# A change to a kernel

A Trainium2 kernel in raw Bass. Each change is traced through the code before it is run; then its result is given, and at the end why.

## The inputs

From the reference program:

~~~python
kernel_name = 'mk_xattn_ffn_d1_seqx_r4_57e658'
~~~

The reference program's inputs, by name, type and shape:

~~~text
x: float32 [4, 512, 256]
ctx_1024: float32 [4, 1601, 256]
L0_xattn_Wq: float32 [256, 256]
L0_xattn_bq: float32 [256]
L0_xattn_Wk: float32 [256, 256]
L0_xattn_bk: float32 [256]
L0_xattn_Wv: float32 [256, 256]
L0_xattn_bv: float32 [256]
L0_xattn_Wo: float32 [256, 256]
L0_xattn_bo: float32 [256]
L0_ffn_gate_w: float32 [8, 256]
L0_ffn_w_up: float32 [8, 768, 256]
L0_ffn_w_down: float32 [8, 256, 384]
L0_ffn_sg_gate: float32 [384, 256]
L0_ffn_sg_up: float32 [384, 256]
L0_ffn_sg_down: float32 [256, 384]
~~~

## The kernel

This version passes the check below. Parts that the changes do not touch are left out, as marked.

~~~python
from contextlib import ExitStack
import concourse.bass as bass
from concourse import mybir
P = 128
F32 = mybir.dt.float32
F32R = mybir.dt.float32r
BF16 = mybir.dt.bfloat16
I32 = mybir.dt.int32
ALU = mybir.AluOpType
ACT = mybir.ActivationFunctionType
AX = mybir.AxisListType
NUM_HEADS = 16
# ... lines 13 to 15 left out
DMA = 16
def build(nc, x, ctxT, wqT, bq, wkT, bk, wvT, bv, woT, bo, gwT, wupT, wdnT, sgT, suT, sdT, out):
    B, S, D = x.shape
    H = NUM_HEADS
    DK = D // H
    HG = P // 32
    NG = H // HG
    HH = P // DK
    C = D // P
    QT = S // P
    N = B * S
    T = N // P
    E = gwT.shape[1]
    HALF = sgT.shape[1]
    M = HALF // P
    TOP_K = 2
    NT = (TOP_K * N + E * (P - 1)) // P
    NT += 1 - NT % 2
    assert M == B - 1
    NJ = TOP_K * T
    NCOL = 2
    NX = 4
    WHO = 2 * TOP_K
# ... lines 39 to 48 stand in the diff
        def sem(name):
            return ctx.enter_context(nc.semaphore(name))
        xn_d = nc.dram_tensor("normed_rows", (N + P, D + WHO), F32, kind="Internal").ap()
        acc = [nc.dram_tensor(f"sum_rows{i}", (N + P, D), F32, kind="Internal").ap() for i in range(2)]
        A = ctx.enter_context(nc.psum_tensor("set_a", [P, 4, 512], F32))
        Bk = ctx.enter_context(nc.psum_tensor("set_b", [P, 4, 512], F32))
        pv_bank = Bk[:, 3, :]
        xs_all = sb("x_res", [P, T, D])
        with nc.sbuf_tensor("w_down", [P, M, E * D], F32) as wdn:
            pass
        wdn_lo = sb("w_down_lo", [P, M, E * D], F32R)
        wsg = sb("w_sg", [P, C, HALF])
        wsu = sb("w_su", [P, C, HALF])
        wsd = sb("w_sd", [P, M, D])
        gw = sb("gate_w", [P, C, E])
        ident = sb("ident", [P, P])
        identb = sb("identb", [P, P], BF16)
        maskb = sb("maskb", [P, P], BF16)
# ... lines 67 to 75 left out
        mean = sb("mean", [P, T])
        rstd = sb("rstd", [P, T])
        std = sb("std", [P, T])
        credit = sb("credit", [P, 2])
        KB = 256
# ... lines 81 to 86 stand in the diff
            pass
        moe = sb("moe", [P, MOE])
        e_xT_hi = sb("e_xT_hi", [P, 2, C, P], F32R)
        e_xT_lo = sb("e_xT_lo", [P, 2, C, P], F32R)
        e_x = sb("e_x", [P, NX, D + WHO])
        e_w = sb("e_w", [P, 2, TOP_K])
        with nc.sbuf_tensor("ahead_of_router", [P, 24 * KB], F32) as ahead:
            with nc.sbuf_tensor("router", [P, 24 * KB], F32) as router:
                pass
        ROUTER = 24 * KB
        wup_hi = sb("wup_hi", [P, C, E * 2 * HALF], F32R)
        with nc.sbuf_tensor("wup", [P, C, E * 2 * HALF], F32) as wup:
            pass
        wup_lo = sb("wup_lo", [P, C, E * 2 * HALF], F32R)
        wdn_hi = sb("w_down_hi", [P, M, E * D], F32R)
        region, size, used = [attention], [REGION], [0]
        def part(words):
            lo = used[0]
            used[0] += words
            assert used[0] <= size[0], used[0] / KB
            return region[0][:, lo:lo + words]
        def parts_of(tensor, words):
            region[0], size[0], used[0] = tensor, words, 0
        xnT = part(C * N).rearrange("p (c n) -> p c n", c=C)
        cT = part(C * N).rearrange("p (c n) -> p c n", c=C)
# ... lines 112 to 126 stand in the diff
        attnT = part(C * S).rearrange("p (c n) -> p c n", c=C)
        cV = part(C * S).rearrange("p (c n) -> p c n", c=C)
        wq = part(C * D).rearrange("p (c n) -> p c n", c=C)
        wk = part(C * D).rearrange("p (c n) -> p c n", c=C)
        wv = part(C * D).rearrange("p (c n) -> p c n", c=C)
        wo = part(C * D).rearrange("p (c n) -> p c n", c=C)
        bv_bc = part(D)
        bo_bc = part(D)
        rc = part(QT * H).rearrange("p (k h) -> p k h", k=QT)
        bqc = part(2)
        bkc = part(2)
        zeros = part(D + WHO)
        xs = [attn, attnT.rearrange("p c (k d) -> p (c k) d", d=D)]
        parts_of(moe, MOE)
        xn2 = part(T * D).rearrange("p (t d) -> p t d", t=T)
        xn2T = part(C * N).rearrange("p (c n) -> p c n", c=C)
        sg = part(M * S).rearrange("p (m n) -> p m n", m=M)
# ... lines 144 to 178 left out
        at_tile = part(NJ * NCOL * NT // 2).bitcast(BF16).rearrange("p (j c t) -> p j c t", j=NJ, c=NCOL)
        ld_x = [sem(f"ld_x{b}") for b in range(B)]
        ld_k, ld_q, ld_ctx, ld_v, ld_o, ld_cv, ld_moe, ld_up = (sem(n) for n in
            ("ld_k", "ld_q", "ld_ctx", "ld_v", "ld_o", "ld_cv", "ld_moe", "ld_up"))
        consts, pads, fills, pad_rows = sem("consts"), sem("pads"), sem("fills"), sem("pad_rows")
# ... lines 184 to 191 stand in the diff
        bo_added = sem("bo_added")
        pv_full, pv_free = sem("pv_full"), sem("pv_free")
        a_full, a_free, b_full, b_free = sem("a_full"), sem("a_free"), sem("b_full"), sem("b_free")
        p_masked, rc_ready, pool_turns = sem("p_masked"), sem("rc_ready"), sem("pool_turns")
        lt_full, lt_read, lg_read, logits_full, route, d_ready, ex_ready, sel_ready = (sem(n) for n in
            ("lt_full", "lt_read", "lg_read", "logits_full", "route", "d_ready", "ex_ready", "sel_ready"))
        rank_full, rank_read = sem("rank_full"), sem("rank_read")
        rconsts, experts_known = sem("rconsts"), sem("experts_known")
        hot_built, hot_full, lists_ready = sem("hot_built"), sem("hot_full"), sem("lists_ready")
        s_up, s_sg, s_h, s_y, s_yfree = (sem(n) for n in ("s_up", "s_sg", "s_h", "s_y", "s_yfree"))
        e_in = [sem(f"e_in{i}") for i in range(NX)]
        added = [sem("added0"), sem("added1")]
        dn_hi, dn_lo, e_hThi = sem("dn_hi"), sem("dn_lo"), sem("e_hThi")
        hot_read, ld_dn = sem("hot_read"), sem("ld_dn")
        y_in = [[sem(f"y_in{i}_{c}") for c in range(B)] for i in range(2)]
        y_added = sem("y_added")
        who_ready, who_stored, e_w2, e_wr = sem("who_ready"), sem("who_stored"), sem("e_w2"), sem("e_wr")
        up_hi, up_lo, wts_ready, e_xhi = (sem(n) for n in ("up_hi", "up_lo", "wts_ready", "e_xhi"))
# ... lines 210 to 236 stand in the diff
        B_ATT = B_GRP0 + B_SLOT
        B_PER = NG * B_SLOT + NA
# ... lines 239 to 245 stand in the diff
            return bank_set[:, n % 2 * 2:n % 2 * 2 + 2, :]
        SPLITS = 8
        EARLY = 4
        def piece(w, i):
            cut = C * E * 2 * HALF // SPLITS
            return w[:].rearrange("p c n -> p (c n)")[:, i * cut:(i + 1) * cut]
        def down_piece(w, i):
            return w[:, i // 2, i % 2 * E * D // 2:(i % 2 + 1) * E * D // 2]
        block = ctx.enter_context(nc.Block())
        @block.sync
        def _(sp):
            x_t = x.rearrange("b (k p) d -> b p k d", p=P)
            def load_x(b):
                sp.dma_start(xs_all[:, b * QT:(b + 1) * QT, :], x_t[b]).then_inc(ld_x[b], DMA)
            def load_ctx(b, done):
                sp.dma_start(cT[:, :, b * S:(b + 1) * S],
                             ctxT[b].rearrange("(c p) n -> p c n", p=P)[:, :, 0:S]).then_inc(done, DMA)
            load_x(0)
            sp.dma_start(wk, wkT.rearrange("(c p) n -> p c n", p=P)).then_inc(ld_k, DMA)
            load_ctx(0, ld_k)
            sp.dma_start(wq, wqT.rearrange("(c p) n -> p c n", p=P)).then_inc(ld_q, DMA)
            sp.dma_start(bqc, bq).then_inc(ld_q, DMA)
            sp.dma_start(bkc, bk).then_inc(ld_q, DMA)
            load_x(1)
            sp.dma_start(wv, wvT.rearrange("(c p) n -> p c n", p=P)).then_inc(ld_v, DMA)
            sp.dma_start(bv_bc, bv.partition_broadcast(P)).then_inc(ld_v, DMA)
            for b in range(2, B):
                load_x(b)
            for b in range(1, B):
                load_ctx(b, ld_ctx)
# ... lines 276 to 294 stand in the diff
            stack(2, 1)
            stack(3, 1)
            def batch(b, final):
                n_b = B_ATT + b * B_PER
                if not final:
                    sp.wait_ge(a_full, A_PRO + b * A_PER - 1)
                    sp.dma_start(cV, ctxT[bass.ds(b + 1, 1)].rearrange("o (c p) n -> p (o c) n", p=P)[:, :, 0:S]
                                 ).then_inc(ld_cv, DMA)
                if not final:
                    stack(0, 2 * b + 2)
                max_rows(2, n_b + MAX_AT)
                if not final:
                    sp.wait_ge(b_full, n_b + B_SLOT)
                    stack(1, 2 * b + 2)
                max_rows(3, n_b + B_SLOT + MAX_AT)
                if final:
                    for w, w_dram in ((wsg, sgT), (wsu, suT), (wsd, sdT), (gw, gwT)):
                        sp.dma_start(w[:], w_dram.rearrange("(c p) n -> p c n", p=P)).then_inc(ld_moe, DMA)
                    for rows in acc:
# ... lines 314 to 316 left out
                else:
                    stack(2, 2 * b + 3)
                    max_rows(0, n_b + 2 * B_SLOT + MAX_AT)
                    sp.wait_ge(b_full, n_b + 3 * B_SLOT)
# ... lines 321 to 324 left out
            sp.wait_ge(fills, 3)
            sp.dma_start(xn_d[N:N + P, :], zeros).then_inc(pad_rows, DMA)
# ... lines 327 to 332 left out
            for b in range(B - 1):
                sp.wait_ge(xs_ready, B + b + 1)
                sp.dma_start(rows_of(xn_d, b), xn2[:, b * QT:(b + 1) * QT, :]).then_inc(xn_stored, DMA)
            sp.wait_ge(a_free, A_ALL)
            sp.wait_ge(pad_rows, DMA)
            sp.wait_ge(acc_zeroed, 2 * DMA)
            for c in range(C):
                sp.dma_start(wup[:, c, :], wupT[c * P:(c + 1) * P]).then_inc(ld_up, DMA)
            sp.wait_ge(who_ready, TOP_K)
            sp.dma_start(xn_d[0:N, D:D + WHO].rearrange("(t p) i -> p t i", p=P), who).then_inc(who_stored, DMA)
            sp.wait_ge(e_up, NT)
            for i in (1, 0):
                sp.wait_ge(added[i], DMA * SUMS[i][NT])
                for b in range(B):
                    sp.dma_start(y_sum[i][:, b * QT:(b + 1) * QT, :], rows_of(acc[i], b)).then_inc(y_in[i][b], DMA)
            sp.wait_ge(stored, DMA * 2 * B)
        @block.gpsimd
        def _(pool):
            g = nc.gpsimd
            g.memset(ident[:], 0.0).then_inc(pads, 1)
            pool.wait_ge(pads, 1)
            g.affine_select(out=ident[:], in_=ident[:], compare_op=ALU.not_equal, fill=1.0, base=0,
                            pattern=[[-1, P]], channel_multiplier=1).then_inc(consts, 1)
            g.memset(identb[:], 0.0).then_inc(pads, 1)
            g.memset(maskb[:], 0.0).then_inc(pads, 1)
            g.memset(beforeb[:], 0.0).then_inc(pads, 1)
            g.memset(onesb[:], 1.0).then_inc(pads, 1)
            pool.wait_ge(pads, 5)
            g.affine_select(out=identb[:], in_=identb[:], compare_op=ALU.not_equal, fill=1.0, base=0,
                            pattern=[[-1, P]], channel_multiplier=1).then_inc(consts, 1)
            g.affine_select(out=maskb[:], in_=maskb[:], compare_op=ALU.is_ge, fill=MASKED, base=0,
                            pattern=[[-1, P]], channel_multiplier=1).then_inc(consts, 1)
# ... lines 365 to 371 stand in the diff
            g.memset(credit[:, 0:1], 0.0).then_inc(s_yfree, 1)
            g.memset(credit[:, 1:2], 0.0).then_inc(e_yr, 1)
            pool.wait_ge(ld_o, DMA * 2)
            pool.wait_ge(xs_ready, B)
            g.tensor_tensor(xs_all[:], xs_all[:],
                            bo_bc.rearrange("p (o d) -> p o d", o=1).to_broadcast([P, T, D]),
                            ALU.add).then_inc(bo_added, 1)
# ... lines 379 to 399 stand in the diff
                    g.affine_select(out=diag, in_=diag, compare_op=ALU.is_ge, fill=0.0, base=0,
                                    pattern=[[0, HG], [1, P]], channel_multiplier=-1).then_inc(p_masked, 1)
            mask_group(B_GRP0)
            with pool.Fori(0, B - 1) as b:
                for s in range(NG):
                    mask_group(B_ATT + b * B_PER + s * B_SLOT, split={0: 2 * b + 2, 2: 2 * b + 3}.get(s))
            for s in range(NG - 1):
                mask_group(B_ATT + (B - 1) * B_PER + s * B_SLOT, last=s == NG - 2)
            pool.wait_ge(a_free, A_ALL)
# ... lines 409 to 420 left out
            def count(dst, pattern, base, per_partition):
# ... lines 422 to 445 left out
            for t in range(NX, NX + 2):
                pool_turn(e_wr, t - NX + 1)
                rows_in_tile(t)
            for t in range(NT):
                if t + NX + 2 < NT:
                    pool_turn(e_wr, t + 3)
# ... lines 452 to 454 left out
        def _(pe):
            mm, tr = nc.tensor.matmul, nc.tensor.transpose
            def ln_transposes(b):
                pe.wait_ge(xs_ready, b + 1)
                for c in range(C):
                    for j in range(QT):
                        last = tr(Bk[:, 2 * LN_PAIR[b] + c, j * P:(j + 1) * P],
                                  xs[b % 2][:, j, c * P:(c + 1) * P], ident[:])
# ... lines 463 to 494 stand in the diff
                    pe.wait_ge(pv_free, count)
# ... lines 496 to 502 stand in the diff
                if tiles[0] == 0:
                    pe.wait_ge(a_free, n - 1)
                    if src is cV:
                        pe.wait_ge(ld_cv, DMA * b)
                for k in tiles:
                    for c in range(C):
                        last = mm(pair(A, par)[:, k // 2, (k % 2) * D:(k % 2 + 1) * D],
                                  src[:, c, k * P:(k + 1) * P], wv[:, c, :], start=c == 0, stop=c == C - 1)
                if tiles[-1] == QT - 1:
                    last.then_inc(a_full, 1)
            def project(par, a, half, b):
                w, src = ((wq, xnT), (wk, cT))[a]
                for c in range(C):
                    last = mm(pair(A, par)[:, a, :], w[:, c, half * P:(half + 1) * P],
                              src[:, c, bass.ds(b * S, S)], start=c == 0, stop=c == C - 1)
                return last
            pe.wait_ge(ld_k, 2 * DMA)
            for half in range(2):
                project(half, 1, half, 0)
            pe.wait_ge(consts, 1)
            ln_transposes(0)
            pe.wait_ge(b_free, 1)
            pe.wait_ge(ld_q, 3 * DMA)
            for half in range(2):
# ... lines 527 to 533 stand in the diff
                rowmax_scores(0, j, 3 + j, 3 + j)
            maxima(MAX_0, B + 2, 1, first=True)
            ln_transposes(1)
            pe.wait_ge(b_free, MAX_0 + 1)
            ln_transposes(2)
            pe.wait_ge(b_free, LN_JOB[1] + 1)
# ... lines 540 to 542 left out
            def slot(g, count, n_b, par_b, rows=None, projection=None, wait_rows=None,
                     pv=True):
                at = 0
                if projection:
                    projection(*rows)
# ... lines 548 to 550 left out
                for kind, j in SLOT:
                    if kind == "R" and rows:
                        rowmax_scores((g + 1) % NG, j, rows[0] + at + j, rows[1] + at + j)
                    elif kind == "PV" and pv:
# ... lines 555 to 561 stand in the diff
                        maxima(n_b + MAX_AT, par_b + MAX_AT, count + 2)
            pe.wait_ge(b_free, B_GRP0)
            slot(0, 0, B_GRP0, B_GRP0, (3 + A_GRP, 3 + A_GRP), wait_rows=(rows_in[1], DMA * 12), pv=False)
            pe.wait_ge(a_free, A_PRO)
            def ln2_transposes(b):
                pe.wait_ge(xs_ready, B + b + 1)
                for c in range(C):
                    n = B_LN2[b] + c
                    pe.wait_ge(b_free, n - 2)
                    for j in range(QT):
                        last = tr(bank(n)[:, j * P:(j + 1) * P], xn2[:, b * QT + j, c * P:(c + 1) * P], ident[:])
                    last.then_inc(b_full, 1)
            def logits(b):
# ... lines 575 to 578 left out
                pe.wait_ge(b_free, B_LN2[b] + C)
# ... lines 580 to 589 left out
            def batch(b, final):
                n_a, par_a = A_PRO + b * A_PER, A_PRO
                n_b, par_b = B_ATT + b * B_PER, B_ATT
                count = b * NG
                def next_half(half):
                    def projection(n, par):
                        pe.wait_ge(a_free, n - 1)
                        project(par, 0, half, b + 1)
                        project(par, 1, half, b + 1).then_inc(a_full, 1)
                    return None if final else projection
                for g in range(1, NG):
                    wait_rows = ((rows_in[g + 1], DMA * 12 * (b + 1)) if g + 1 < NG else
                                 (rows_in[0], DMA * 12 * (b + 2)) if not final else None)
                    projection = next_half(g // 2) if g != 2 else None
                    rows = None if final and g == 3 else (n_a, par_a)
                    slot(g, count + g, n_b, par_b, rows, projection, wait_rows)
# ... lines 606 to 615 left out
                else:
                    slot(0, count + NG, n_b, par_b, (n_a, par_a), wait_rows=(rows_in[1], DMA * 12 * (b + 2)))
                    n_a, par_a = n_a + A_GRP, par_a + A_GRP
                    n_b, par_b = n_b + B_SLOT, par_b + B_SLOT
                pe.wait_ge(pv_free, count + NG)
                for i in range(2):
                    pe.wait_ge(a_free, n_a - 1)
# ... lines 623 to 633 left out
                pe.wait_ge(a_free, n_a)
                for tiles in A_TILES:
                    pe.wait_ge(b_free, n_b - 2)
# ... lines 637 to 646 left out
                pe.wait_ge(a_free, n_a - 1)
                pe.wait_ge(b_free, n_b)
# ... lines 649 to 653 left out
                if not final:
                    pe.wait_ge(a_free, n_a)
# ... lines 656 to 680 left out
            pe.wait_ge(a_free, A_ALL)
# ... lines 682 to 717 left out
            def up(t, a, e):
                pe.wait_ge(e_xTr, t + 1)
                for i in range(2):
                    for c in range(C):
                        cols = bass.ds(e * (2 * HALF) + i * HALF, HALF)
                        dst = A[:, 2 * a + i, 0:HALF]
# ... lines 724 to 734 left out
            def down(t, a, e):
# ... lines 736 to 738 left out
                dst = Bk[:, 2, 0:D]
# ... lines 740 to 777 left out
            down(NT - 3, (NT - 3) % 2, e_last[0])
            hidden_t(NT - 1, (NT - 1) % 2)
            down(NT - 2, (NT - 2) % 2, e_last[1])
            down(NT - 1, (NT - 1) % 2, e_last[2])
# ... lines 782 to 785 left out
        @block.scalar
        def _(act):
            copy = lambda o, i: nc.scalar.activation(o, i, ACT.Copy)
            def deviations(i, lo, hi):
# ... lines 790 to 825 stand in the diff
                        max_rows(n, par)
                        n, par = n + 1, par + 1
                    act.wait_ge(b_full, n + 1)
# ... lines 829 to 836 stand in the diff
            def ln2_copies(b):
                for c in range(C):
                    n = B_LN2[b] + c
                    act.wait_ge(b_full, n + 1)
                    copy(xn2T[:, c, b * S:(b + 1) * S], bank(n)).then_inc(b_free, 1)
            def p_v(g, count):
                act.wait_ge(pv_full, count + 1)
                copy(oT[:, g, :], pv_bank).then_inc(pv_free, 1)
            def batch(b, final):
                n, par = B_ATT + b * B_PER, B_ATT
# ... lines 847 to 857 stand in the diff
                    p_v(NG - 1, count + NG - 1)
                    ln2_copies(0)
                    ln2_copies(1)
                    n, par = n + 2 * C, par + 2 * C
                else:
                    n, par = exps(n, par, (NG - 1, count + NG - 1))
                for tiles in A_TILES:
                    act.wait_ge(b_full, n + 1)
                    w = len(tiles) * P
                    copy(attnT.rearrange("p c n -> p (c n)")[:, tiles[0] * P:tiles[0] * P + w],
                         bank(par)[:, 0:w]).then_inc(b_free, 1)
# ... lines 869 to 872 left out
            exps(B_GRP0, B_GRP0)
# ... lines 874 to 876 left out
            def logits_copy(b):
                act.wait_ge(lt_full, b + 1)
                copy(lgT[b], LOGITS_IN[b][0:E, :]).then_inc(lt_read, 1)
# ... lines 880 to 895 left out
            def hi_parts(pieces):
                for i in pieces:
                    copy(piece(wup_hi, i), piece(wup, i)).then_inc(up_hi, 1)
# ... lines 899 to 917 left out
            def silu(t, a):
                act.wait_ge(e_up, t + 1)
                nc.scalar.activation(e_sg[:, a, :], A[:, 2 * a, 0:HALF], ACT.Silu).then_inc(e_sgr, 1)
            def hidden_t(t, a):
                act.wait_ge(e_ht, t + 1)
                copy(e_hT_hi[:, a], Bk[:, 1, 0:M * P].rearrange("p (c n) -> p c n", c=M)).then_inc(e_hThi, 1)
# ... lines 924 to 955 left out
        def _(dve):
            v = nc.vector
            def moments(i, lo, hi, seen):
# ... lines 959 to 963 left out
                v.tensor_tensor(a, me, mo, ALU.subtract).then_inc(ln_step, 1)
# ... lines 965 to 968 left out
                v.tensor_scalar(c, c, 1.0 / D, EPS, ALU.mult, ALU.add).then_inc(mean_done, 1)
# ... lines 970 to 973 left out
                v.reciprocal(rstd[:, lo:hi], std[:, lo:hi]).then_inc(mean_done, 1)
                dve.wait_ge(mean_done, 3 * i + 3)
            def normalised(b, dst):
                for j in range(QT):
                    t = b * QT + j
                    last = v.tensor_scalar(dst(j), xs_all[:, bass.ds(t, 1), :], mean[:, bass.ds(t, 1)],
                                           rstd[:, bass.ds(t, 1)], ALU.subtract, ALU.mult)
# ... lines 981 to 984 left out
                    v.bn_stats(stats[:, b * QT + j, :], xs_all[:, b * QT + j, :]).then_inc(st_done, 1)
            def values(n, half, par):
                dve.wait_ge(a_full, n + 1)
                for a, (bias, scale) in enumerate(((bqc, SCALE), (bkc, 1.0))):
# ... lines 989 to 1010 stand in the diff
                vv = pair(A, par).rearrange("p a (k h i) -> p (a k) h i", k=2, h=H)
                bb = bv_bc.rearrange("p (o h i) -> p o h i", o=1, h=H).to_broadcast([P, QT, H, DK])
                v.tensor_tensor(vaug[:, :, :, 0:DK], vv, bb, ALU.add).then_inc(a_free, 1)
            dve.wait_ge(fills, 3)
            dve.wait_ge(ld_v, DMA * 2)
            add_v(2, 2)
            for b in range(2, B):
                statistics(b)
# ... lines 1019 to 1052 stand in the diff
                        dve.wait_ge(b_full, LN_JOB[b - 2] + 1)
                        normalised(b, lambda j: xs[b % 2][:, j:j + 1, :]).then_inc(xs_ready, 1)
            def down_lo(i):
                dve.wait_ge(dn_hi, i + 1)
                v.tensor_tensor(down_piece(wdn_lo, i), down_piece(wdn, i), down_piece(wdn_hi, i),
                                ALU.subtract).then_inc(dn_lo, 1)
            def batch(b, final):
                n, par = A_PRO + b * A_PER, A_PRO
                for g in range(1, NG + 1):
                    splits = g in (1, 3) and not final
                    if final and g >= NG - 1:
# ... lines 1064 to 1077 left out
                for i in range(2):
# ... lines 1079 to 1081 left out
                    v.reciprocal(rci, o[:, :, :, DK]).then_inc(rc_ready, 1)
                    dve.wait_ge(rc_ready, 2 * b + i + 1)
                    v.tensor_tensor(attn[:, 2 * i:2 * i + 2, :].rearrange("p k (h i) -> p k h i", h=H),
                                    o[:, :, :, 0:DK],
                                    rci.rearrange("p k (h o) -> p k h o", o=1).to_broadcast([P, 2, H, DK]),
                                    ALU.mult).then_inc(a_free, 1)
# ... lines 1088 to 1094 left out
                rows = xs_all[:, bass.ds(b * QT, QT), :]
                v.tensor_tensor(rows, pair(A, par).rearrange("p a (k d) -> p (a k) d", k=2), rows,
                                ALU.add).then_inc(a_free, 1)
                dve.wait_ge(a_free, n + 1)
# ... lines 1099 to 1118 left out
            v.tensor_copy(lg, A[:, 2, 0:TE].rearrange("p (t e) -> p t e", e=E)).then_inc(lg_read, 1)
# ... lines 1120 to 1124 left out
            def shared_y(b):
                dve.wait_ge(s_y, b + 1)
                rows = xs_all[:, bass.ds(b * QT, QT), :]
# ... lines 1128 to 1140 left out
            v.tensor_tensor(dl, m2, m1, ALU.subtract).then_inc(d_ready, 1)
# ... lines 1142 to 1192 left out
            def lo_part(i):
                dve.wait_ge(up_hi, i + 1)
                v.tensor_tensor(piece(wup_lo, i), piece(wup, i), piece(wup_hi, i), ALU.subtract).then_inc(up_lo, 1)
# ... lines 1196 to 1206 left out
            v.tensor_reduce(tok, lists, AX.X, ALU.add).then_inc(hot_read, 1)
# ... lines 1208 to 1215 left out
            def rows_lo(t, a):
                dve.wait_ge(e_xhi, t + 1)
                v.tensor_tensor(e_xT_lo[:, a], Bk[:, 0, 0:C * P].rearrange("p (c n) -> p c n", c=C),
                                e_xT_hi[:, a], ALU.subtract).then_inc(e_xTr, 1)
            def weights(t, x, first=False):
# ... lines 1221 to 1223 left out
                v.scalar_tensor_tensor(out=both, in0=e_x[:, x, D + TOP_K:D + WHO], scalar=expert_f[:, bass.ds(t, 1)],
                                       in1=e_x[:, x, D:D + TOP_K], op0=ALU.is_equal, op1=ALU.mult).then_inc(e_w2, 1)
                dve.wait_ge(e_w2, t + 1)
                v.tensor_reduce(weight_of[:, bass.ds(t, 1)], both, AX.X, ALU.add).then_inc(e_wr, 1)
            def hidden(t, a):
                dve.wait_ge(e_sgr, t + 1)
                v.tensor_tensor(e_h[:, a, :], A[:, 2 * a + 1, 0:HALF], e_sg[:, a, :], ALU.mult).then_inc(e_hr, 1)
            def hidden_lo(t, a):
                dve.wait_ge(e_hThi, t + 1)
                v.tensor_tensor(e_hT_lo[:, a], Bk[:, 1, 0:M * P].rearrange("p (c n) -> p c n", c=M),
                                e_hT_hi[:, a], ALU.subtract).then_inc(e_hTr, 1)
# ... lines 1235 to 1285 left out
            for m in range(M):
                shared_h(3, m)
                add_sum(1, slice(m * QT, (m + 1) * QT), (y_in[1][m], DMA))
            add_sum(1, slice(T - QT, T), (y_in[1][B - 1], DMA))
            for c in range(2 * B):
                dve.wait_ge(y_added, c // 2 + 1)
                add_sum(0, slice(2 * c, 2 * c + 2), (y_in[0][c // 2], DMA))
            dve.wait_ge(s_y, B)
            for i in range(2):
                dve.wait_ge(y_added, B + 2 * (B - 1) + i + 1)
                rows = xs_all[:, (B - 1) * QT + 2 * i:(B - 1) * QT + 2 * i + 2, :]
                v.tensor_tensor(rows, Bk[:, 2 + i, :].rearrange("p (k d) -> p k d", k=2), rows,
                                ALU.add).then_inc(s_yfree, 1)
def kernel(x, ctx_1024, L0_xattn_Wq, L0_xattn_bq, L0_xattn_Wk, L0_xattn_bk, L0_xattn_Wv, L0_xattn_bv,
           L0_xattn_Wo, L0_xattn_bo, L0_ffn_gate_w, L0_ffn_w_up, L0_ffn_w_down, L0_ffn_sg_gate,
           L0_ffn_sg_up, L0_ffn_sg_down):
    import numpy as np
# ... lines 1303 to 1310 stand in the diff
        "wqT": by_group(np.transpose(L0_xattn_Wq)), "bq": np.transpose(by_group(L0_xattn_bq).reshape(2, -1)),
        "wkT": by_group(np.transpose(L0_xattn_Wk)), "bk": np.transpose(by_group(L0_xattn_bk).reshape(2, -1)),
        "wvT": np.transpose(L0_xattn_Wv), "bv": L0_xattn_bv,
        "woT": np.transpose(L0_xattn_Wo), "bo": L0_xattn_bo,
        "gwT": np.transpose(L0_ffn_gate_w),
        "wupT": np.transpose(L0_ffn_w_up, (2, 0, 1)).reshape(L0_ffn_w_up.shape[2], -1),
        "wdnT": np.transpose(L0_ffn_w_down, (2, 0, 1)).reshape(L0_ffn_w_down.shape[2], -1),
        "sgT": np.transpose(L0_ffn_sg_gate),
        "suT": np.transpose(L0_ffn_sg_up),
        "sdT": np.transpose(L0_ffn_sg_down),
    }
    arrays = {k: np.ascontiguousarray(v) for k, v in arrays.items()}
    nc = bacc.Bacc("TRN2", target_bir_lowering=False, num_devices=1, dynamic_dma_scratch_size=4096)
    aps = {k: nc.dram_tensor(f"in_{k}", a.shape, mybir.dt.from_np(a.dtype), kind="ExternalInput").ap()
           for k, a in arrays.items()}
    out = nc.dram_tensor("out", x.shape, mybir.dt.from_np(np.dtype(x.dtype)), kind="ExternalOutput").ap()
# ... lines 1327 to 1329 left out
~~~

## The check

Each version is built for the chip and then run in the instruction-level simulator with its race detector on. The run must end, and the outputs must be finite and agree with the reference within bounds. A version can fail by a data race, a semaphore race, a deadlock, NaN or inf, wrong values, a read of memory that it has not written, or a refusal by the build. The simulator fills memory that was never written with NaN and refuses most reads of bytes that still belong to an earlier tile.

## Change 1, to the kernel above

~~~diff
--- before.py
+++ after.py
@@ -39,10 +39,11 @@
     SUM_OF = [t % 2 for t in range(NT)]
     SUMS = [[SUM_OF[:t].count(i) for t in range(NT + 1)] for i in range(2)]
     SCALE = float(DK) ** -0.5
-    Q_PART = (0, 0, 1, 1, 0, 2)
-    K_PART = (0, 1, 0, 1, 2, 0)
+    Q_PART = (0, 1, 0)
+    K_PART = (0, 0, 1)
     ROWS = DK * len(Q_PART)
-    assert S == 512 and D == 256 and H == 2 * HH and ROWS == 96
+    HIGH = P // 2
+    assert S == 512 and D == 256 and H == 2 * HH and ROWS == 48 and HG == 4
     with ExitStack() as ctx:
         def sb(name, shape, dt=F32):
             return ctx.enter_context(nc.sbuf_tensor(name, shape, dt))
@@ -81,6 +82,17 @@
         REGION = 140 * KB
         with nc.sbuf_tensor("attention", [P, REGION], F32) as attention:
             pass
+        STACKS_AT = 2 * C * N + sum(HG * (S - P * k) for k in range(QT))
+        STACKS = 2 * (H // 2) * S + 2 * 2 * S + QT * 2 * HG + S + P
+        with nc.sbuf_tensor("ahead_of_stacks", [P, STACKS_AT], F32):
+            with nc.sbuf_tensor("qstack", [P, H // 2, S], F32R) as qstack, \
+                    nc.sbuf_tensor("kstack", [P, H // 2, S], F32R) as kstack, \
+                    nc.sbuf_tensor("qk_hi", [P, 2, S], F32R) as qk_hi, \
+                    nc.sbuf_tensor("qk_lo", [P, 2, S], F32R) as qk_lo, \
+                    nc.sbuf_tensor("mparts", [P, QT, 2, 2, 2], F32R) as mparts, \
+                    nc.sbuf_tensor("mrows", [P, S], F32R) as mrows, \
+                    nc.sbuf_tensor("identr", [P, P], F32R) as identr:
+                pass
         MOE = 39 * KB
         with nc.sbuf_tensor("e_hT_hi", [P, 2, M, P], F32R) as e_hT_hi, \
                 nc.sbuf_tensor("e_hT_lo", [P, 2, M, P], F32R) as e_hT_lo:
@@ -112,15 +124,9 @@
         pT_at = [sum(HG * (S - P * j) for j in range(k)) for k in range(QT + 1)]
         pT_all = part(pT_at[QT])
         pT = [pT_all[:, pT_at[k]:pT_at[k + 1]].rearrange("p (h q) -> p h q", h=HG) for k in range(QT)]
-        qstack = part(2 * HH * S // 2).bitcast(BF16).rearrange("p (a h n) -> p a h n", a=2, h=HH)
-        kstack = part(2 * HH * S // 2).bitcast(BF16).rearrange("p (a h n) -> p a h n", a=2, h=HH)
+        part(STACKS)
         val = part(2 * S).rearrange("p (a n) -> p a n", a=2)
-        rem = part(2 * S).rearrange("p (a n) -> p a n", a=2)
-        parts = part(2 * 3 * S // 2).bitcast(BF16).rearrange("p (a i n) -> p a i n", a=2, i=3)
-        mneg = part(QT * HG).rearrange("p (k h) -> p k h", k=QT)
-        mrem = part(QT * HG).rearrange("p (k h) -> p k h", k=QT)
-        mparts = part(QT * 3 * HG // 2).bitcast(BF16).rearrange("p (k i h) -> p k i h", k=QT, i=3)
-        mrows = part(S // 2).bitcast(BF16)
+        mneg = part(QT * HG).rearrange("p (k a r) -> p k a r", k=QT, a=2)
         vaug = part(QT * H * 32).rearrange("p (k h w) -> p k h w", k=QT, h=H)
         oT = part(NG * S).rearrange("p (g n) -> p g n", g=NG)
         attn = part(QT * D).rearrange("p (k d) -> p k d", k=QT)
@@ -184,8 +190,7 @@
         xn_stored, acc_zeroed = sem("xn_stored"), sem("acc_zeroed")
         st_done, ln_step, std_ready, xs_ready = sem("st_done"), sem("ln_step"), sem("std_ready"), sem("xs_ready")
         mean_done = sem("mean_done")
-        val_ready, part1_ready, rem_ready, part2_ready, parts_ready = (sem(n) for n in
-            ("val_ready", "part1_ready", "rem_ready", "part2_ready", "parts_ready"))
+        val_ready, hi_ready, lo_ready = sem("val_ready"), sem("hi_ready"), sem("lo_ready")
         rows_in = [sem(f"rows_in{g}") for g in range(NG)]
         mpart_step, mparts_ready, max_in = (sem(n) for n in
             ("mpart_step", "mparts_ready", "max_in"))
@@ -210,27 +215,24 @@
         e_xt, e_xTr, e_up, e_sgr, e_hr, e_ht, e_hTr, e_yf, e_yr = (sem(n) for n in
             ("e_xt", "e_xTr", "e_up", "e_sgr", "e_hr", "e_ht", "e_hTr", "e_yf", "e_yr"))
         stored = sem("stored")
-        def heads_in_pair(k):
-            return max(2, min(HG, 1024 // ((k + 1) * P)) & ~1)
-        def heads_in_bank(k):
-            return 1 if k < 2 else min(HG, 512 // (S - k * P))
-        R_JOBS = [(k, h, heads_in_pair(k)) for k in range(QT - 1, -1, -1) for h in range(0, HG, heads_in_pair(k))]
+        R_JOBS = [(3, (0,)), (3, (1,)), (2, (0,)), (2, (1,)), (1, (0, 1)), (0, (0, 1))]
         A_GRP = len(R_JOBS)
         A_PRO = 3 + 2 * A_GRP
         A_PER = NG * A_GRP + 2 + 2 + 1 + 1
         A_ALL = A_PRO + B * A_PER - 2 * A_GRP - 3
-        S_JOBS = [(k, h, heads_in_bank(k)) for k in range(QT) for h in range(0, HG, heads_in_bank(k))]
+        S_JOBS = [(k, a, pr, 1 if k < 2 else 2) for k in range(QT)
+                  for pr in (range(2) if k < 2 else range(1)) for a in range(2)]
         S_N = len(S_JOBS)
         B_SLOT = S_N + 1
-        SLOT = [("R", 0), ("PV", 0), ("R", 1), ("PV", 1), ("R", 2),
-                ("S", 0), ("R", 3), ("S", 1), ("R", 4), ("S", 2), ("S", 3), ("R", 5), ("S", 4), ("S", 5),
-                ("S", 6), ("S", 7), ("PV", 2), ("PV", 3), ("S", 8), ("MAX", 0), ("S", 9), ("S", 10)]
+        SLOT = [("R", 0), ("PV", 0), ("R", 1), ("PV", 1), ("R", 2), ("S", 0), ("S", 1), ("S", 2), ("R", 3),
+                ("S", 3), ("R", 4), ("S", 4), ("R", 5), ("S", 5), ("S", 6), ("S", 7), ("PV", 2), ("PV", 3),
+                ("S", 8), ("MAX", 0), ("S", 9), ("S", 10), ("S", 11)]
         LOGITS_IN = [A[:, 0, :], A[:, 1, :], pv_bank, A[:, 0, :]]
         assert A_ALL % 2 == 0
         MAX_AT = 9
         assert [n for kind, n in SLOT if kind == "R"] == list(range(A_GRP))
         assert [n for kind, n in SLOT if kind == "S"] == list(range(S_N))
-        A_TILES = [range(i, min(i + 3, C * QT)) for i in range(0, C * QT, 3)]
+        A_TILES = [range(i, i + 4) for i in range(0, C * QT, 4)]
         NA = len(A_TILES)
         LN_JOB, LN_PAIR, MAX_0 = (0, 2, 3, 4), (0, 0, 1, 0), 1
         B_GRP0 = B + 1
@@ -239,7 +241,7 @@
         B_LAST = B_ATT + B * B_PER - B_SLOT - 1 - NA
         B_LN2 = [B_LAST, B_LAST + C, B_LAST + 2 * C + NA, B_LAST + 3 * C + NA]
         assert B == 4
-        assert A_PER % 2 == 0 and B_PER % 3 == 0 and B_SLOT % 3 == 0
+        assert A_PER % 2 == 0 and B_PER % 3 == 0
         def bank(par):
             return Bk[:, (par - B) % 3, :]
         def pair(bank_set, n):
@@ -276,19 +278,22 @@
             sp.dma_start(wo, woT.rearrange("(c p) n -> p c n", p=P)).then_inc(ld_o, DMA)
             sp.dma_start(bo_bc, bo.partition_broadcast(P)).then_inc(ld_o, DMA)
             def stack(g, u):
-                half, mine = g // 2, slice(g % 2 * 64, g % 2 * 64 + 64)
-                heads = slice(g % 2 * HG, g % 2 * HG + HG)
-                for part, made in enumerate((part1_ready, part2_ready, parts_ready)):
+                for part, (made, src) in enumerate(((hi_ready, qk_hi), (lo_ready, qk_lo))):
                     for a, (dst, order) in enumerate(((qstack, Q_PART), (kstack, K_PART))):
                         sp.wait_ge(made, 2 * u + a + 1)
                         for j, part_of in enumerate(order):
-                            if part_of == part:
-                                sp.dma_start(dst[DK * j:DK * (j + 1), half, heads, :],
-                                             parts[mine, a, part, :]).then_inc(rows_in[g], DMA)
+                            for high in range(2):
+                                if part_of == part:
+                                    to, frm = HIGH * high + DK * j, HIGH * (g % 2) + 32 * high
+                                    sp.dma_start(dst[to:to + DK, 2 * g:2 * g + 2, :].bitcast(F32),
+                                                 src[frm:frm + 32, a, :].bitcast(F32)).then_inc(rows_in[g], DMA)
             def max_rows(g, n):
                 sp.wait_ge(b_free, n + 1)
-                h = g % 2 * HG
-                sp.dma_start(qstack[ROWS:ROWS + 3, g // 2, h:h + HG, :], mrows[0:3 * HG, :]).then_inc(max_in, DMA)
+                for high in range(2):
+                    to = HIGH * high + ROWS
+                    sp.dma_start(qstack[to:to + 2, 2 * g:2 * g + 2, :].bitcast(F32),
+                                 mrows[HG * high:HG * (high + 1), :].bitcast(F32)).then_inc(max_in, DMA)
+            sp.wait_ge(fills, 1)
             stack(0, 0)
             stack(1, 0)
             max_rows(0, MAX_0)
@@ -365,7 +370,7 @@
             g.affine_select(out=beforeb[:], in_=beforeb[:], compare_op=ALU.is_ge, fill=1.0, base=0,
                             pattern=[[-1, P]], channel_multiplier=1).then_inc(consts, 1)
             pool.wait_ge(consts, 4)
-            g.memset(kstack[ROWS:P], 1.0).then_inc(fills, 1)
+            g.memset(kstack[:], 1.0).then_inc(fills, 1)
             pool.wait_ge(fills, 1)
             g.memset(zeros, 0.0).then_inc(fills, 1)
             g.memset(vaug, 1.0).then_inc(fills, 1)
@@ -379,21 +384,14 @@
             def pool_turn(signal, count):
                 pool.wait_ge(signal, count)
                 pool.sem_inc(pool_turns)
-            def remainders(u):
+            def low_parts(u):
                 for a in range(2):
-                    pool_turn(part1_ready, 2 * u + a + 1)
-                    g.tensor_tensor(rem[:, a, :], val[:, a, :], parts[:, a, 0, :], ALU.subtract).then_inc(rem_ready, 1)
-            def part3(u):
-                for a in range(2):
-                    pool_turn(part2_ready, 2 * u + a + 1)
-                    g.tensor_tensor(parts[:, a, 2, :], rem[:, a, :], parts[:, a, 1, :],
-                                    ALU.subtract).then_inc(parts_ready, 1)
+                    pool_turn(hi_ready, 2 * u + a + 1)
+                    g.tensor_tensor(qk_lo[:, a, :], val[:, a, :], qk_hi[:, a, :], ALU.subtract).then_inc(lo_ready, 1)
             def mask_group(n, last=False, split=None):
                 if split is not None:
-                    remainders(split)
+                    low_parts(split)
                 for k in range(QT):
-                    if k == 2 and split is not None:
-                        part3(split)
                     jobs = sum(job[0] <= k for job in S_JOBS)
                     pool_turn(b_free, n + jobs + (1 if jobs > MAX_AT and not last else 0))
                     diag = pT[k][:, :, 0:P]
@@ -463,32 +461,34 @@
                 last.then_inc(b_full, 1)
             def rowmax_scores(g, j, n, par):
                 pe.wait_ge(a_free, n - 1)
-                k, h0, heads = R_JOBS[j]
+                k, prs = R_JOBS[j]
                 w = (k + 1) * P
-                in_bank = heads // 2 if k else HG
-                for i in range(heads):
-                    h = g % 2 * HG + h0 + i
-                    dst = pair(A, par)[:, i // in_bank, i % in_bank * w:(i % in_bank + 1) * w]
-                    mm(dst, qstack[0:ROWS, g // 2, h, k * P:w], kstack[0:ROWS, g // 2, h, 0:w],
-                       start=True, stop=False)
-                    last = mm(dst[:, k * P:w], identb[:], maskb[:], start=False, stop=True)
+                for i, pr in enumerate(prs):
+                    for high in range(2):
+                        rows = slice(HIGH * high, HIGH * high + ROWS)
+                        mm(pair(A, par)[:, high, i * w:(i + 1) * w], qstack[rows, 2 * g + pr, k * P:w],
+                           kstack[rows, 2 * g + pr, 0:w], start=True, stop=False, tile_position=(HIGH * high, 0))
+                    for high in range(2):
+                        last = mm(pair(A, par)[:, high, i * w + k * P:(i + 1) * w], identb[:], maskb[:],
+                                  start=False, stop=True)
                 last.then_inc(a_full, 1)
             def maxima(n, par, g_count, first=False):
                 pe.wait_ge(mparts_ready, g_count)
                 if not first:
                     pe.wait_ge(b_free, n - 2)
                 for k in range(QT):
-                    last = mm(bank(par)[0:3 * HG, k * P:(k + 1) * P],
-                              mparts[:, k].rearrange("p i h -> p (i h)"), identb[:], start=True, stop=True)
+                    last = mm(bank(par)[0:2 * HG, k * P:(k + 1) * P],
+                              mparts[:, k].rearrange("p a i r -> p (a i r)"), identr[:], start=True, stop=True)
                 last.then_inc(b_full, 1)
             def scoresT(g, j, n, par):
                 pe.wait_ge(b_free, n - 2)
-                k, h0, heads = S_JOBS[j]
+                k, high, pr, heads = S_JOBS[j]
                 w = S - k * P
+                rows = slice(HIGH * high, HIGH * high + ROWS + 2)
                 for i in range(heads):
-                    h = g % 2 * HG + h0 + i
-                    last = mm(bank(par)[:, i * w:(i + 1) * w], kstack[0:ROWS + 3, g // 2, h, k * P:(k + 1) * P],
-                              qstack[0:ROWS + 3, g // 2, h, k * P:S], start=True, stop=True)
+                    last = mm(bank(par)[:, i * w:(i + 1) * w], kstack[rows, 2 * g + pr + i, k * P:(k + 1) * P],
+                              qstack[rows, 2 * g + pr + i, k * P:S], start=True, stop=True,
+                              tile_position=(HIGH * high, 0))
                 last.then_inc(b_full, 1)
             def probs_v(g, count, k):
                 if k == 0:
@@ -496,7 +496,7 @@
                 pe.wait_ge(p_masked, count * QT + k + 1)
                 for h in range(HG):
                     last = mm(pv_bank[32 * h:32 * h + 32, k * P:S], vaug[:, k, HG * g + h, :],
-                              pT[k][:, h, :], start=k == 0, stop=k == QT - 1, tile_position=(0, 32 * h))
+                              pT[k][:, h % 2 * 2 + h // 2, :], start=k == 0, stop=k == QT - 1, tile_position=(0, 32 * h))
                 if k == QT - 1:
                     last.then_inc(pv_full, 1)
             def project_v(n, par, b, src=cV, tiles=range(QT)):
@@ -527,7 +527,7 @@
                 project(half, 0, half, 0).then_inc(a_full, 1)
             pe.wait_ge(ld_v, DMA * 2)
             project_v(2, 2, 0, cT)
-            pe.wait_ge(consts, 4)
+            pe.wait_ge(consts, 5)
             pe.wait_ge(fills, 3)
             pe.wait_ge(rows_in[0], DMA * 12)
             for j in range(A_GRP):
@@ -555,7 +555,7 @@
                         probs_v((g - 1) % NG, count - 1, j)
                     elif kind == "S":
                         if j == 0:
-                            pe.wait_ge(max_in, DMA * (count + 1))
+                            pe.wait_ge(max_in, 2 * DMA * (count + 1))
                         skip = 1 if rows and j >= MAX_AT else 0
                         scoresT(g, j, n_b + j + skip, par_b + j + skip)
                     elif kind == "MAX" and rows:
@@ -790,36 +790,33 @@
                 act.wait_ge(ln_step, 5 * (i + 1))
                 nc.scalar.activation(std[:, lo:hi], st_a[:, lo:hi], ACT.Sqrt).then_inc(std_ready, 1)
             deviations(0, 0, QT)
-            def part1(u, n, moved=None):
+            def hi_parts_of(u, n, moved=None):
                 if moved is not None:
                     groups, count = moved
                     for g in groups:
                         act.wait_ge(rows_in[g], DMA * 12 * count)
                 for a in range(2):
                     act.wait_ge(*((val_ready, u + 1), (a_free, n + 1))[a])
-                    copy(parts[:, a, 0, :], val[:, a, :]).then_inc(part1_ready, 1)
-            def part2(u):
-                for a in range(2):
-                    act.wait_ge(rem_ready, 2 * u + a + 1)
-                    copy(parts[:, a, 1, :], rem[:, a, :]).then_inc(part2_ready, 1)
+                    copy(qk_hi[:, a, :], val[:, a, :]).then_inc(hi_ready, 1)
             def ln_copy(b):
                 act.wait_ge(b_full, LN_JOB[b] + 1)
                 copy(xnT[:, :, b * S:(b + 1) * S], pair(Bk, LN_PAIR[b])).then_inc(b_free, 1)
             ln_copy(0)
-            part1(0, 0)
-            part2(0)
+            hi_parts_of(0, 0)
+            act.wait_ge(consts, 1)
+            copy(identr[:], ident[:]).then_inc(consts, 1)
             deviations(1, QT, T)
-            part1(1, 1, ((0, 1), 1))
-            part2(1)
+            hi_parts_of(1, 1, ((0, 1), 1))
             def max_rows(n, par):
                 act.wait_ge(b_full, n + 1)
-                copy(mrows[0:3 * HG, :], bank(par)[0:3 * HG, :]).then_inc(b_free, 1)
+                copy(mrows[0:2 * HG, :], bank(par)[0:2 * HG, :]).then_inc(b_free, 1)
             def down_hi(i):
                 if i == 0:
                     act.wait_ge(ld_dn, DMA * M)
                 copy(down_piece(wdn_hi, i), down_piece(wdn, i)).then_inc(dn_hi, 1)
-            def exps(n, par, pv=None, rows=True, split=None, down={}):
-                for j, (k, h, heads) in enumerate(S_JOBS):
+            def exps(n, par, pv=None, rows=True, down={}):
+                for j, (k, high, pr, heads) in enumerate(S_JOBS):
+                    h = 2 * high + pr
                     if pv and j == MAX_AT:
                         p_v(*pv)
                     if rows and j == MAX_AT:
@@ -829,8 +826,6 @@
                     nc.scalar.activation(pT[k][:, h:h + heads, :], bank(par)[:, 0:heads * (S - k * P)],
                                          ACT.Exp).then_inc(b_free, 1)
                     n, par = n + 1, par + 1
-                    if split is not None and (k, h + heads) == (1, HG):
-                        part2(split)
                     if j in down:
                         down_hi(down[j])
                 return n, par
@@ -847,11 +842,10 @@
                 n_a = A_PRO + b * A_PER
                 count = b * NG
                 for g in range(1, NG):
-                    u = None
                     if g != 2 and not final:
                         u, job = (2 * b + 2, n_a) if g == 1 else (2 * b + 3, n_a + 2 * A_GRP + 1)
-                        part1(u, job, ((2, 3), b + 1) if g == 1 else ((0, 1), b + 2))
-                    n, par = exps(n, par, (g - 1, count + g - 1), not (final and g == NG - 1), u,
+                        hi_parts_of(u, job, ((2, 3), b + 1) if g == 1 else ((0, 1), b + 2))
+                    n, par = exps(n, par, (g - 1, count + g - 1), not (final and g == NG - 1),
                                   {3: 2 * g - 2, 7: 2 * g - 1} if final else {})
                 if final:
                     deviations(2, 0, T - QT)
@@ -989,22 +983,16 @@
                     last = v.tensor_scalar(val[:, a, :], pair(A, par)[:, a, :], bias[:, half:half + 1], scale,
                                            ALU.add, ALU.mult)
                     last.then_inc(a_free if a else val_ready, 1)
-            def remainders(u):
+            def low_parts(u):
                 for a in range(2):
-                    dve.wait_ge(part1_ready, 2 * u + a + 1)
-                    v.tensor_tensor(rem[:, a, :], val[:, a, :], parts[:, a, 0, :], ALU.subtract).then_inc(rem_ready, 1)
-            def part3(u):
-                for a in range(2):
-                    dve.wait_ge(part2_ready, 2 * u + a + 1)
-                    last = v.tensor_tensor(parts[:, a, 2, :], rem[:, a, :], parts[:, a, 1, :], ALU.subtract)
-                    last.then_inc(parts_ready, 1)
+                    dve.wait_ge(hi_ready, 2 * u + a + 1)
+                    v.tensor_tensor(qk_lo[:, a, :], val[:, a, :], qk_hi[:, a, :], ALU.subtract).then_inc(lo_ready, 1)
             statistics(0)
             moments(0, 0, QT, QT)
             normalised(0, lambda j: xs[0][:, j:j + 1, :]).then_inc(xs_ready, 1)
             statistics(1)
             values(0, 0, 0)
-            remainders(0)
-            part3(0)
+            low_parts(0)
             values(1, 1, 1)
             def add_v(n, par):
                 dve.wait_ge(a_full, n + 1)
@@ -1019,34 +1007,23 @@
             moments(1, QT, T, T)
             normalised(1, lambda j: xs[1][:, j:j + 1, :]).then_inc(xs_ready, 1)
             def rowmax(j, n, par):
-                k, h, heads = R_JOBS[j]
+                k, prs = R_JOBS[j]
                 dve.wait_ge(a_full, n + 1)
-                if k:
-                    src = pair(A, par)[:, :, 0:heads // 2 * (k + 1) * P].rearrange("p a (h n) -> p a h n",
-                                                                                 h=heads // 2)
-                    dst = mneg[:, k, h:h + heads].rearrange("p (a h) -> p a h", a=2)
-                else:
-                    src = pair(A, par)[:, 0, :].rearrange("p (h n) -> p h n", h=HG)
-                    dst = mneg[:, k, :]
-                v.tensor_reduce(dst, src, AX.X, ALU.max, negate=True).then_inc(a_free, 1)
+                src = pair(A, par)[:, :, 0:len(prs) * (k + 1) * P].rearrange("p a (r n) -> p a r n", r=len(prs))
+                v.tensor_reduce(mneg[:, k, :, prs[0]:prs[0] + len(prs)], src, AX.X, ALU.max,
+                                negate=True).then_inc(a_free, 1)
             def max_parts(n, g_count):
                 dve.wait_ge(a_free, n)
-                s0 = (g_count - 1) * 3
-                v.tensor_copy(mparts[:, :, 0, :], mneg).then_inc(mpart_step, 1)
-                dve.wait_ge(mpart_step, s0 + 1)
-                v.tensor_tensor(mrem, mneg, mparts[:, :, 0, :], ALU.subtract).then_inc(mpart_step, 1)
-                dve.wait_ge(mpart_step, s0 + 2)
-                v.tensor_copy(mparts[:, :, 1, :], mrem).then_inc(mpart_step, 1)
-                dve.wait_ge(mpart_step, s0 + 3)
-                v.tensor_tensor(mparts[:, :, 2, :], mrem, mparts[:, :, 1, :], ALU.subtract).then_inc(mparts_ready, 1)
+                hi = mparts[:, :, :, 0, :]
+                v.tensor_copy(hi, mneg).then_inc(mpart_step, 1)
+                dve.wait_ge(mpart_step, g_count)
+                v.tensor_tensor(mparts[:, :, :, 1, :], mneg, hi, ALU.subtract).then_inc(mparts_ready, 1)
             for g in range(2):
                 for j in range(A_GRP):
                     n = 3 + g * A_GRP + j
                     rowmax(j, n, n)
                     if g == 0 and j == 1:
-                        remainders(1)
-                    if g == 0 and j == 3:
-                        part3(1)
+                        low_parts(1)
                 max_parts(3 + (g + 1) * A_GRP, g + 1)
                 if g == 0:
                     for b in range(2, B):
@@ -1303,8 +1280,8 @@
     import concourse.bacc as bacc
     from concourse.bass_utils import run_bass_kernel_spmd
     def by_group(a):
-        return np.transpose(np.reshape(a, (-1, 4, NUM_HEADS // 4, a.shape[-1] // NUM_HEADS)),
-                            (0, 1, 3, 2)).reshape(-1, a.shape[-1])
+        return np.transpose(np.reshape(a, (-1, 4, 2, 2, a.shape[-1] // NUM_HEADS)),
+                            (0, 1, 3, 4, 2)).reshape(-1, a.shape[-1])
     arrays = {
         "x": x,
         "ctxT": np.transpose(ctx_1024, (0, 2, 1)),
~~~

### Trace

1. The diff, in order.
 - Parts go from three bf16 pieces to two F32R pieces; ROWS becomes 48 and HIGH 64.
 - `qstack`, `kstack`, `qk_hi`, `qk_lo`, `mparts`, `mrows` and `identr` become named tensors laid over `part(STACKS)`.
 - `val_ready`, `hi_ready` and `lo_ready` replace five semaphores.
 - R_JOBS, S_JOBS, SLOT and A_TILES are rebuilt, and the `B_SLOT % 3` assertion goes.
 - `stack` and `max_rows` DMAs are rewritten, with a new `sp.wait_ge(fills, 1)`.
 - Pool: memset of all of `kstack`; `low_parts` replaces `remainders` and `part3`.
 - PE: row-tiled scores, `maxima` through `identr`, a new pT index, and `consts` waited to 5.
 - ACT: `hi_parts_of`, the `identr` copy that increments `consts`, and `mrows` of 8 rows.
 - DVE: `low_parts`, `rowmax` and `max_parts`.
 - Host: `by_group` gets a new order.

2. Does the overlay match the parts? Before it come `xnT` and `cT`, C*N each, then pT: 8192 + 5120 words, equal to STACKS_AT. STACKS = 8192 + 2048 + 32 + 512 + 128 = 10912 words, which is the sum of the seven tensors. The removed parts held 11048 words, so the region does not grow. This closes.

3. Do head orders agree? `by_group` reshapes heads as (group, x, y, DK) and emits (group, y, DK, x). The local head is 2x+y, and its partition is 32y + 2d + x. `stack` reads 32 rows from `HIGH*(g%2)+32*high` into 16 rows by 2 pairs, so high = y and pr = x. `exps` puts a head in pT slot 2*high+pr. `probs_v` reads `h % 2 * 2 + h // 2`, the same slot. The orders agree.

4. Do the products come out? Row blocks give q_hi·k_hi, q_lo·k_hi and q_hi·k_lo. Rows 48 and 49 of each half of `kstack` stay 1.0, against the negative maximum's hi and lo parts. `mparts` flattens to a*4+i*2+r, and `max_rows` takes 4 rows per high as (i, r) into two partitions by two pairs. The meaning is kept.

5. Are DMA counts right? The hi parts make 4 q and 4 k DMAs, the lo parts 2 and 2: 12, matching `DMA * 12`. `max_rows` makes 2, matching `2 * DMA * (count + 1)`. These are whole totals, as the Trainium skill's DMA page on bandwidth and descriptors demands.

6. Can the memset overwrite stacked rows? Pool memsets `kstack` and increments `fills`; SP waits for `fills` 1 before `stack(0, 0)`. Later stacks follow on SP, so this closes.

7. Do B counters hold without `B_SLOT % 3`? S jobs number 4+4+2+2 = 12, so B_SLOT = 13. NA = 2 and B_PER = 4*13+2 = 54, divisible by 3, so the fixed `par` still names the right bank in every loop trip. In the final batch ACT consumes 13+13+12 = 38 from 162 past B_ATT, reaching 200; B_LAST is 216-13-1-2 = 200. For Pool, jobs by k are 4, 8, 10 and 12, adding one above 9, which fits MAX between S8 and S9. Closed.

8. Can row tiles collide in PSUM? In `rowmax_scores` the two high tiles write `pair(...)[:, high]`, different banks. The full-row mask matmul follows each on shared array rows. For jobs with two pairs, the second start clears bits only after the first pair's mask is issued. In `scoresT`, neighbouring jobs switch row half but also bank. Reuse three jobs later waits `b_free, n - 2`. The PSUM page's row-tile warning is respected.

9. Are the stacks overwritten early? `stack(0, 2b+2)` follows `hi_ready`, which follows a projection issued behind slot 0's scores. `stack(1)` waits `b_full, n_b + B_SLOT`, and `stack(3)` waits `n_b + 3*B_SLOT`. Is `qk_lo` overwritten under its DMAs? ACT waits `rows_in` for both groups before the next `hi_ready`, and Pool or DVE waits for `hi_ready`. Both close.

10. Is `val` reused safely? In the prologue DVE runs `low_parts(0)` after both hi copies, then writes `val` on the same in-order engine. In the loop, PE's later projection follows `p_masked`, which Pool raises after `low_parts`. `mneg` has the same shape: its last reader and next writer are both on DVE. `mrows` is rewritten only after PE passed `max_in`.

11. Are operand shapes legal? `max_parts` uses three free dimensions at most; `tensor_reduce` has a, r and n. Outputs stay within 512 fp32 per bank: 512, 384, 512 and 256 columns. A_TILES now take 4*128 = 512 columns, exactly one bank. Nothing printed shows a rule against the F32R memset or the F32 bitcast DMAs.

12. Who raises `consts`? Pool raises it once for `ident`, then for `identb`, `maskb` and `beforeb`: four in all. Pool then runs `pool.wait_ge(consts, 4)`. The new ACT lines are `act.wait_ge(consts, 1)` and `copy(identr[:], ident[:]).then_inc(consts, 1)`. PE's `wait_ge(consts, 5)` needs all five, so that wait is exact. `wait_ge(consts, 1)` on ACT and PE can be met only by Pool's first, since ACT's comes after it.

13. Can Pool's wait for 4 be met otherwise? Three Pool increments plus ACT's make 4 while the `beforeb` select is outstanding. Is ACT's increment held until after Pool's wait? ACT's chain is `ln_copy(0)` (PE transposes after `consts` 1 and `xs_ready` 1), then `hi_parts_of(0, 0)` on `val_ready` and `a_free` from DVE's `values(0, 0, 0)`, fed by `ld_k` and `ld_q`. None of these printed waits requires `fills` or the later Pool selects. SP's new `fills` wait stands before `stack`, which `hi_parts_of(0, 0)` does not need. DVE's `fills` wait comes after `values(1, 1, 1)`. Nothing orders ACT's increment with Pool's wait.

14. Forecast. Layout, counts, banks and reuse hold. The remaining fault is `consts`, now shared by two engines, with Pool's threshold 4 reachable by two different sets of increments. Long loads probably make ACT late in time, but lateness is not an ordering, and a race detector judges ordering. A semaphore race is expected at that early wait, before any value can be compared.

Verdict before the run: it fails with a semaphore race (chance of passing: 23 in 100).

### Result

The version was refused by the build.

~~~text
AssertionError: memset: ap has dtype dt.float32r, which MEMSET cannot write (the compiler back end fails NEFF generation with NCC_IXCG864, an ISA check); memset a float32 bitcast of the access pattern instead, ap.bitcast(dt.float32), which fills it with the constant's float32 bits (a float32r matmul truncates the low 12 mantissa bits of whatever the tile holds)
  line 1304, in kernel: build(nc, *aps.values(), out)
  line 354, in build: @block.gpsimd
  line 373, in _: g.memset(kstack[:], 1.0).then_inc(fills, 1)
~~~

## Trying a fix

The message refuses `g.memset(kstack[:], 1.0)`, its line 373: MEMSET cannot write dt.float32r. Change 1 set this off by declaring `kstack` as F32R and passing it to the memset, where the bf16 part had gone before. The message's cure keeps everything: fill a float32 bitcast. The bits of 1.0 have zero low mantissa, so truncating 12 of them loses nothing. No other printed memset has an F32R destination.

The build stopped before the race of step 13 could be judged. Pool's `wait_ge(consts, 4)` still shares `consts` with ACT's increment, ordered neither after that wait nor after all four Pool increments. A semaphore of its own for `identr` leaves Pool's count exact.

~~~diff
--- before.py
+++ after.py
@@ -192,4 +192,5 @@
         mean_done = sem("mean_done")
         val_ready, hi_ready, lo_ready = sem("val_ready"), sem("hi_ready"), sem("lo_ready")
+        identr_ready = sem("identr_ready")
         rows_in = [sem(f"rows_in{g}") for g in range(NG)]
         mpart_step, mparts_ready, max_in = (sem(n) for n in
@@ -371,5 +372,5 @@
                             pattern=[[-1, P]], channel_multiplier=1).then_inc(consts, 1)
             pool.wait_ge(consts, 4)
-            g.memset(kstack[:], 1.0).then_inc(fills, 1)
+            g.memset(kstack[:].bitcast(F32), 1.0).then_inc(fills, 1)
             pool.wait_ge(fills, 1)
             g.memset(zeros, 0.0).then_inc(fills, 1)
@@ -528,5 +529,6 @@
             pe.wait_ge(ld_v, DMA * 2)
             project_v(2, 2, 0, cT)
-            pe.wait_ge(consts, 5)
+            pe.wait_ge(consts, 4)
+            pe.wait_ge(identr_ready, 1)
             pe.wait_ge(fills, 3)
             pe.wait_ge(rows_in[0], DMA * 12)
@@ -805,5 +807,5 @@
             hi_parts_of(0, 0)
             act.wait_ge(consts, 1)
-            copy(identr[:], ident[:]).then_inc(consts, 1)
+            copy(identr[:], ident[:]).then_inc(identr_ready, 1)
             deviations(1, QT, T)
             hi_parts_of(1, 1, ((0, 1), 1))
~~~

The bitcast keeps address, size and value, and the `fills` count stays at 3. `consts` again has only Pool's four increments, and PE still waits for the ACT copy through `identr_ready`. Five semaphores had become three, so one more stays below the earlier number. The main risk is another refusal or ordering fault in the new row-tiled F32R matmuls or the overlaid tensors, which the early build stop hid. The traced counts favour a pass. Chance of passing: 69 in 100.

The patched version failed with a data race.

~~~text
RaceCondition: Single-core race (core 0)
WRITE(attention) without proper synchronization with prior op READ(attention) which is DVE instruction #23, but this WRITE is only synchronized with DVE instructions through #22.
Prior Instruction I-4271 : DVE TensorTensor wait:S[hi_ready]>=1 out=[dt.float32r@qk_lo_set:[[1024, 128], [1, 512]]] in=[dt.float32@attention_set+24224:[[35840, 128], [1, 512]], dt.float32r@qk_hi_set:[[1024, 128], [1, 512]]] op=AluOpType.subtract  update:S[lo_ready]++1
[cut]
~~~

### A second try, on top of the first

The refusal is gone and the run reached the race detector, so the first try's memset edit held; the new fault was hidden behind it. DVE instruction #23 reads `attention` at word 24224, which is 13312 + 10912, the start of `val`; it is the subtraction of `low_parts(0)` for a = 0. The cut message does not name the write. The only printed writer of `val` is `values`, so it is `values(1, 1, 1)`. Its only wait is `a_full`, while `hi_ready` proves DVE through `values(0, 0, 0)`, #22. The old `part3(0)` waited `part2_ready`, behind ACT's wait on `rem_ready`, and so covered the read; change 1 removed it. DVE must wait for `lo_ready` 2. Step 10's appeal to in-order issue was wrong.

~~~diff
--- before.py
+++ after.py
@@ -996,4 +996,5 @@
             values(0, 0, 0)
             low_parts(0)
+            dve.wait_ge(lo_ready, 2)
             values(1, 1, 1)
             def add_v(n, par):
~~~

Two `low_parts(0)` increments satisfy the wait, and every later `lo_ready` increment follows it, so it adds neither a race nor a deadlock. Later reuse of `val` is covered: DVE's `mparts_ready` and Pool's `p_masked` reach PE before the next projection. `mneg` has the same shape, but its next `rowmax` waits for `a_full` raised after PE's `mparts_ready` wait. Races in the left-out loop lines and precision with two parts remain the risks. Chance of passing: 73 in 100.

The patched version passed the check.

The run confirms that the patched version builds, ends race-free and agrees with the reference; it was not run on a chip. The bitcast and the wait for `lo_ready` 2 each removed a fault that a run had shown. No run tested the `identr_ready` hunk alone, so no run has shown a race on `consts`. The new wait makes DVE finish `low_parts(0)` before `values(1, 1, 1)`; the two-part F32R scheme stays whole. No run shows whether a chip would meet the early reuse of `val`: VectorE takes its instructions in order, and the second subtraction of `low_parts(0)` stands between the reported read and the write.

## Why change 1 failed

The deciding rule is the build's: a memset needs a destination dtype that MEMSET can write, and float32r is not one. Before the change the filled rows were a BF16 view, which it can write.

The second fault has its own rule: the detector wants an engine's completed read proven by a wait or an explicit drain before the bytes are written again, between two VectorE instructions too. The longer chain through three parts supplied that proof for `val`.

On a chip. The build refuses this version, so no program exists and nothing reaches a chip.

The trace in hindsight. Step 11 went wrong. It looked at the F32R memset and closed with "Nothing printed shows a rule against the F32R memset or the F32 bitcast DMAs", so the absence of a rule stood in for a check of the operand. The printed diff held a hint: both `stack` and `max_rows` cast F32R tensors with `.bitcast(F32)`, while the memset names `kstack[:]` uncast. ACT's copies and the `tensor_tensor` subtractions also write F32R uncast and stay so in the patched version, so the hint was weak.

Steps 12 to 14 found a real gap in the ordering: Pool's `pool.wait_ge(consts, 4)` could be met with ACT's increment among the four. An increment that a wait does not count is safe when it is ordered after the wait or after the increments that the wait counts, and ACT's is ordered after neither. The patched version removes it with `identr_ready`. The build refusal comes first, so the forecast named the wrong failure, and no run showed what the detector makes of the gap.

Step 10 closed `val` with "on the same in-order engine". The Trainium skill's VectorE page on perf modes says a same-engine read-after-write still needs a semaphore, so sharing an engine is not by itself an ordering. The case here is a write after a read, which that warning does not describe, but the detector objected to it in the first try's run. With `dve.wait_ge(lo_ready, 2)` the check passed. Step 14's claim that reuse holds falls with step 10.

To carry over. When a change turns a buffer into float32r, check each instruction that writes it, memset above all, for whether it can write that dtype; an uncast fill beside DMAs that do cast with `.bitcast(F32)` deserves a doubt of its own. When it also shortens a chain of semaphores, ask which reuse of a buffer the removed waits had covered, on the same engine too.
